# A change to a kernel

A Trainium2 kernel in raw Bass. Each change is traced through the code before it is run; then its result is given, and at the end why.

## The inputs

From the reference program:

~~~python
kernel_name = 'mk_xattn_ffn_d2_seqx_r8_3fcbf3'
~~~

The reference program's inputs, by name, type and shape:

~~~text
x: float32 [8, 128, 512]
ctx_4096: float32 [8, 128, 512]
mask_BxSxS2_bk0: bool [8, 128, 128]
L0_xattn_position_bias: float32 [32, 128, 128]
L0_xattn_ln_weight: float32 [512]
L0_xattn_w_q: float32 [4096, 512]
L0_xattn_w_k: float32 [4096, 512]
L0_xattn_w_v: float32 [4096, 512]
L0_xattn_w_out: float32 [512, 4096]
L0_ffn_weight: float32 [512, 512]
L1_xattn_Wq: float32 [512, 512]
L1_xattn_Wk: float32 [512, 128]
L1_xattn_Wv: float32 [512, 128]
L1_xattn_Wo: float32 [512, 512]
L1_ffn_lora_A: float32 [8, 16, 512]
L1_ffn_lora_B: float32 [8, 512, 16]
L1_ffn_W: float32 [512, 512]
L1_ffn_bias: float32 [512]
L1_ffn_lora_weights: float32 [8]
~~~

## The kernel

This version passes the check below. Parts that the changes do not touch are left out, as marked.

~~~python
from contextlib import ExitStack
import concourse.bass as bass
from concourse import mybir
F32 = mybir.dt.float32
F32R = mybir.dt.float32r
BF16 = mybir.dt.bfloat16
F16 = mybir.dt.float16
U8 = mybir.dt.uint8
U32 = mybir.dt.uint32
ALU = mybir.AluOpType
ACT = mybir.ActivationFunctionType
AX_X = mybir.AxisListType.X
P = 128
B = 8
TOK = B * P
D = 512
DC = D // P
H0 = 32
GH = 2
G = H0 // GH
PAIRS = B // 2
U = 2 * GH
UC = U * P
STEPS = G * PAIRS
PER_LOOP = 2 * PAIRS
LOOPS = STEPS // PER_LOOP
HALF = TOK // 2
WCOLS = DC * GH * P
EPS = 1e-5
NEG = 1e30
QMAX = 127.0
ROUND = 1.5 * 2.0 ** 23
H1, HD1, KVH = 32, 16, 8
HPC = P // HD1
SCALE1 = float(HD1) ** -0.5
LORA_SCALE = 2.0
TINY = 1e-30
def wait(eng, sem, count):
    if isinstance(count, int) and count <= 0:
        return
    eng.wait_ge(sem, count)
def build_program(nc, x, ctxT, w0, pos_bias, mask, lnw, ffn_w, wq1, wkv1, wo1, lora_a,
                  lora_b, lora_w, w1T, bias1, out):
    with ExitStack() as whole:
        def sem(name):
            return whole.enter_context(nc.semaphore(name))
        def psum(name):
            return whole.enter_context(nc.psum_tensor(name, [P, UC], F32))
        def sb(name, shape, dt, stack=whole):
            return stack.enter_context(nc.sbuf_tensor(name, shape, dt))
        banks = [psum(f"bank{i}") for i in range(8)]
        pQ, pK, pV, pS, pT, pA = banks[:6]
        pY = banks[6:]
        ident = sb("ident", [P, P], F32)
        identb = sb("identb", [P, P], BF16)
        y = sb("y", [P, B, D], F32)
        cT = [sb(f"cT_{n}", [P, DC, TOK], F32R) for n in ("hi", "lo")]
        craw = sb("craw", [P, 2, DC, HALF], F32)
        wscale = sb("wscale", [P, DC], F32)
        winv = sb("winv", [P, DC], F32)
        mhalf = sb("mhalf", [P, B], F32)
        loraw = sb("loraw", [P, 1], F32)
        wv0 = [sb(f"wv0_{n}", [P, DC, GH * P], F32R) for n in ("hi", "lo")]
        def bank_of(b):
            return banks[3 + b % 2]
        l0 = ExitStack()
        def s0(name, shape, dt):
            return sb(name, shape, dt, l0)
        wv = [wv0, [s0(f"wv1_{n}", [P, DC, GH * P], F32R) for n in ("hi", "lo")]]
        xT = [s0(f"xT_{n}", [P, DC, TOK], F32R) for n in ("hi", "lo")]
        wq = [s0(f"wq_{n}", [P, GH, DC, P], F32R) for n in ("hi", "lo")]
        wk = [s0(f"wk_{n}", [P, GH, DC, P], F32R) for n in ("hi", "lo")]
        wo = [[s0(f"wo{i}_{n}", [P, GH, D], F32R) for n in ("hi", "lo")] for i in range(2)]
        raw = {m: s0(f"raw_{m}", [P, WCOLS], F32) for m in "qkvo"}
        qT = s0("qT", [P, GH, TOK], F32)
        kT = s0("kT", [P, GH, TOK], F32)
        V = s0("V", [P, B, GH * P], F32)
        pb = [s0(f"pb{i}", [P, GH, P], F32) for i in range(2)]
        mb = s0("mb", [P, B, P], F32)
        seen = s0("seen", [P, B], F32)
        comb = s0("comb", [P, 2, GH, P], F32)
        S = s0("S", [P, 2, GH, P], F32)
        Pr = s0("Pr", [P, U, P], F32)
        PT = s0("PT", [P, UC], F32)
        aT = [s0(f"aT_{n}", [P, U, P], F32R) for n in ("hi", "lo")]
        nmax = s0("nmax", [P, U], F32)
        ssum = s0("ssum", [P, U], F32)
        rsum = s0("rsum", [P, U], F32)
        hx = [craw[:, i].rearrange("p c n -> p (c n)").rearrange("p (b n) -> p b n", b=4)
                                                for i in range(2)]
        mask8 = s0("mask8", [P, B, P], U8)
        lnwb, square = Pr[:, :, :].rearrange("p u n -> p (u n)"), PT
        st6 = s0("st6", [P, B, 6], F32)
        mv = s0("mv", [P, B, 2], F32)
        ve = s0("ve", [P, B], F32)
        rs = s0("rs", [P, B], F32)
        ms = s0("ms", [P, B], F32)
        mse = s0("mse", [P, B], F32)
        r2 = s0("r2", [P, B], F32)
        w_in = {m: sem(f"w_in_{m}") for m in "qkvo"}
        pb_in = [sem(f"pb_in{i}") for i in range(2)]
        c_in = [sem(f"c_in{i}") for i in range(2)]
        x_in = [sem(f"x_in{i}") for i in range(2)]
        mask_in, lnw_in = sem("mask_in"), sem("lnw_in")
        split = {m: sem(f"split_{m}") for m in "qkvo"}
        w_hi = sem("w_hi")
        hi0, c_split = sem("hi0"), sem("c_split")
        half_set, ident0, ident_done = sem("half_set"), sem("ident0"), sem("ident_done")
        mb_done, stat_done, aggr_done, ve_done = sem("mb_done"), sem("stat_done"), sem("aggr_done"), sem("ve_done")
        rs_done, h_done, sq_done, mse_done = sem("rs_done"), sem("h_done"), sem("sq_done"), sem("mse_done")
        r2_done, xn_done, xt_done = sem("r2_done"), sem("xn_done"), sem("xt_done")
        xhi_done, x_split, y_init = sem("xhi_done"), sem("x_split"), sem("y_init")
        q_done, k_done, v_done = sem("q_done"), sem("k_done"), sem("v_done")
        q_out, k_out, v_out = sem("q_out"), sem("k_out"), sem("v_out")
        comb_done, sc_done, biased, maxed = sem("comb_done"), sem("sc_done"), sem("biased"), sem("maxed")
# ... lines 116 to 157 left out
        big_raw = craw[:, 1]
        wkv1s = wv[0]
        SC, PTB, OB, M = banks[0:2], banks[2:4], banks[4:6], banks[6:8]
        ffn_in, small_in, loraw_in, bias_in = sem("ffn_in"), sem("small_in"), sem("loraw_in"), sem("bias_in")
        wq1_in, wo1_in, w1_in = sem("wq1_in"), sem("wo1_in"), sem("w1_in")
        wmax_done, chain, pchain = sem("wmax_done"), sem("chain"), sem("pchain")
        kd_in = sem("kd_in0"), sem("kd_in1")
        lora_done, w1_merged, wq_chain = sem("lora_done"), sem("w1_merged"), sem("wq_chain")
# ... lines 166 to 178 left out
        MISC = ("ffn_transpose", "ffn_product", "transpose", "q_product", "o_transpose", "wo_product", "w1_product")
        UNITS = 2 * DC
        ALL_UNITS = UNITS * B
# ... lines 182 to 211 left out
        def copied_by_dve(n):
            return n % 4 == 3
        block = whole.enter_context(nc.Block())
        def stat_cols(item):
            return slice(item[1] % 2, item[1] % 2 + 1) if item[2] == 2 else slice(0, 2)
        def is_last(it):
            return isinstance(it, int) and it == LOOPS - 1
        def steps(eng, step):
            for u in range(PER_LOOP):
                step(0, u)
            with eng.Fori(1, LOOPS - 1) as it:
                for u in range(PER_LOOP):
                    step(it, u)
            for u in range(PER_LOOP):
                step(LOOPS - 1, u)
        def qk_task(u):
            s = u % PAIRS
            return s % 2, (1 if s < 2 else 0)
        @block.sync
        def _(sp):
            def load(m, g, count):
                wait(sp, split[m], count)
                src = w0[bass.ds(g * 4 + "qkvo".index(m), 1)].rearrange("a p n -> p (a n)")
                sp.dma_start(raw[m][:, :], src).then_inc(w_in[m], 16)
            load("k", 0, 0)
            sp.dma_start(craw[:, 0], ctxT[:, 0]).then_inc(c_in[0], 16)
            load("v", 0, 0)
            sp.dma_start(craw[:, 1], ctxT[:, 1]).then_inc(c_in[1], 16)
            for i in range(2):
                sp.dma_start(y[:, 4 * i:4 * i + 4, :], x[4 * i:4 * i + 4].rearrange("b p d -> p b d"))\
                    .then_inc(x_in[i], 16)
            load("q", 0, 0)
            sp.dma_start(lnwb, lnw.partition_broadcast(P)).then_inc(lnw_in, 16)
            sp.dma_start(mask8[:, :, :].bitcast(U32), mask.rearrange("b p k -> p b k")).then_inc(mask_in, 16)
            sp.dma_start(pb[0][:, :, :], pos_bias[0]).then_inc(pb_in[0], 16)
            load("o", 0, 0)
            load("v", 1, 1)
            sp.wait_ge(xt_done, B)
            sp.dma_start(wkv_raw, wkv1.rearrange("p c n -> p (c n)")).then_inc(small_in, 16)
            sp.dma_start(la, lora_a).then_inc(small_in, 16)
            sp.dma_start(lb, lora_b).then_inc(small_in, 16)
            sp.dma_start(loraw[:, :], lora_w).then_inc(loraw_in, 16)
            sp.dma_start(big_raw, ffn_w).then_inc(ffn_in, 16)
            def group(it, par):
                g = it * 2 + par
                if not is_last(it):
                    load("v", g + 2, g + 2)
                if not (is_last(it) and par == 1):
                    load("q", g + 1, 2 * (g + 1))
                    load("k", g + 1, 2 * (g + 1))
                    load("o", g + 1, g + 1)
                    wait(sp, comb_done, PAIRS * g)
                    sp.dma_start(pb[1 - par][:, :, :],
                                 pos_bias[bass.ds(g + 1, 1)].rearrange("a p h k -> p (a h) k"))\
                        .then_inc(pb_in[1 - par], 16)
# ... lines 267 to 273 left out
            for w, names, landed in ((wq1, "qk", wq1_in), (wo1, "vo", wo1_in)):
                for i, m in enumerate(names):
                    sp.wait_ge(split[m], 2 * G if w is wq1 else G)
                    sp.dma_start(raw[m][:, :].rearrange("p (c n) -> p c n", c=2), w[:, 2 * i:2 * i + 2]).then_inc(landed, 16)
            sp.wait_ge(wT_done, DC)
            sp.dma_start(big_raw, w1T).then_inc(w1_in, 16)
            sp.wait_ge(q_done, STEPS)
            sp.dma_start(biasb[:, :], bias1.partition_broadcast(P)).then_inc(bias_in, 16)
            sp.wait_ge(k1_split, 2)
            sp.wait_ge(zeroed, 1)
# ... lines 284 to 299 left out
        def _(pool):
            pool.memset(ident[:, :], 0.0).then_inc(ident0, 1)
            pool.memset(mhalf[:, :], -0.5).then_inc(half_set, 1)
            pool.wait_ge(ident0, 1)
            pool.affine_select(out=ident[:, :], in_=ident[:, :], compare_op=ALU.not_equal, fill=1.0,
                               base=0, pattern=[[-1, P]], channel_multiplier=1).then_inc(ident_done, 1)
            pool.wait_ge(half_set, 1)
            pool.wait_ge(ident_done, 1)
            pool.tensor_copy(identb[:, :], ident[:, :]).then_inc(ident_done, 1)
            for half in range(2):
                tiles = slice(4 * half, 4 * half + 4)
                pool.wait_ge(ve_done, half + 1)
                pool.tensor_tensor(rs[:, tiles], ve[:, tiles], mhalf[:, tiles], ALU.pow).then_inc(rs_done, 1)
                for i in range(4):
                    b = 4 * half + i
                    pool.wait_ge(h_done, b + 1)
                    pool.tensor_tensor(y[:, b, :], y[:, b, :], hx[half][:, i, :], ALU.add).then_inc(y_init, 1)
                pool.wait_ge(mse_done, half + 1)
                pool.tensor_tensor(r2[:, tiles], mse[:, tiles], mhalf[:, tiles], ALU.pow).then_inc(r2_done, 1)
            pool.wait_ge(mb_done, 1)
            def step(it, u):
                t, par, s = it * PER_LOOP + u, u // PAIRS, u % PAIRS
                if s == 0:
                    wait(pool, pb_in[par], 16 * (it + 1))
                wait(pool, biased, t)
                pool.tensor_tensor(comb[:, :, :, :],
                                   pb[par][:, :, :].unsqueeze(1).to_broadcast([P, 2, GH, P]),
                                   mb[:, 2 * s:2 * s + 2, :].unsqueeze(2).to_broadcast([P, 2, GH, P]),
                                   ALU.add).then_inc(comb_done, 1)
            steps(pool, step)
            pool.wait_ge(v_done, STEPS)
            pool.memset(ones[:, :], 1.0).then_inc(pchain, 1)
            pool.wait_ge(wmax_done, 1)
            for c in range(DC):
                pool.tensor_tensor(wsdiag[:, c * P:(c + 1) * P], ident[:, :], wscale[:, c:c + 1].to_broadcast([P, P]),
                                   ALU.mult).then_inc(diag_done, 1)
            pool.wait_ge(kv_done, 4)
            for c in cT:
                pool.memset(c[:, :, :].bitcast(F32), 0.0).then_inc(pchain, 1)
            pool.wait_ge(pchain, 3)
            pool.sem_inc(zeroed, 1)
            n = 0
            for item in plan:
                kind = item[0]
                if kind == "stats":
                    n += 1
                    cols = stat_cols(item)
                    pool.wait_ge(ve1_done, n)
                    pool.tensor_tensor(rs1[item[2]][:, cols], ve1[item[2]][:, cols], mhalf[:, cols], ALU.pow)\
                        .then_inc(rs1_done, 1)
                elif kind == "ffn_product":
                    b = item[1]
                    pool.wait_ge(o16_done, b + 1)
                    pool.tensor_tensor(y[:, b, :], y[:, b, :], o16[:, b % 2, :], ALU.add).then_inc(x2_done, 1)
                elif kind == "norm3":
                    b = item[1]
                    wait(pool, bias_in, 16)
                    pool.wait_ge(hC_done, b + 1)
                    pool.tensor_tensor(y[:, b, :], y[:, b, :], biasb[:, :], ALU.add).then_inc(bias_added, 1)
        @block.scalar
        def _(act):
            def copy(dst, src, done):
                act.activation(dst, src, ACT.Copy).then_inc(done, 1)
            def evac_qk(done, n, bank, dst, h, half, said):
                wait(act, done, n)
                copy(dst[:, h, half * HALF:(half + 1) * HALF], bank[:, :], said)
            def evac_v(n, s):
                wait(act, v_done, n)
                copy(V[:, 2 * s:2 * s + 2, :], pV[:, :].rearrange("p (b n) -> p b n", b=2), v_out)
            act.wait_ge(w_in["k"], 16)
            copy(flat4(wk[0]), raw["k"][:, :], hi0)
            act.wait_ge(c_in[0], 16)
            copy(cT[0][:, :, 0:HALF], craw[:, 0], hi0)
            act.wait_ge(w_in["v"], 16)
            copy(flat3(wv[0][0]), raw["v"][:, :], hi0)
            act.wait_ge(c_in[1], 16)
            copy(cT[0][:, :, HALF:TOK], craw[:, 1], hi0)
            evac_qk(k_done, 1, pK, kT, 0, 0, k_out)
            evac_qk(k_done, 2, pK, kT, 1, 0, k_out)
            act.wait_ge(w_in["q"], 16)
            copy(flat4(wq[0]), raw["q"][:, :], hi0)
            act.wait_ge(w_in["o"], 16)
            copy(flat3(wo[0][0]), raw["o"][:, :], hi0)
            evac_v(1, 0)
            evac_v(2, 1)
            evac_v(3, 2)
            evac_v(4, 3)
            for half in range(2):
                for i in range(4):
                    b = 4 * half + i
                    act.wait_ge(h_done, b + 1)
                    wait(act, sq_done, b)
                    act.activation(square[:, :], hx[half][:, i, :], ACT.Square, accum_out=ms[:, b:b + 1])\
                        .then_inc(sq_done, 1)
                if half == 1:
                    act.wait_ge(w_in["v"], 32)
                    copy(flat3(wv[1][0]), raw["v"][:, :], hi0)
                for i in range(4):
                    b = 4 * half + i
                    act.wait_ge(xt_done, b + 1)
                    copy(xT[0][:, :, b * P:(b + 1) * P], bank_of(b)[:, :].rearrange("p (c n) -> p c n", c=DC), xhi_done)
                if half == 0:
                    evac_qk(q_done, 1, pQ, qT, 0, 0, q_out)
                    evac_qk(q_done, 2, pQ, qT, 1, 0, q_out)
            def step(it, u):
                t, s = it * PER_LOOP + u, u % PAIRS
                wait(act, maxed, t + 1)
                for i in range(U):
                    act.activation(Pr[:, i, :], S[:, i // GH, i % GH, :], ACT.Exp, bias=nmax[:, i:i + 1],
                                   accum_out=ssum[:, i:i + 1]).then_inc(exp_done, 1)
                h, half = qk_task(u)
                if not (is_last(it) and u >= PER_LOOP - 2):
                    evac_qk(q_done, t + 3, pQ, qT, h, half, q_out)
                    evac_qk(k_done, t + 3, pK, kT, h, half, k_out)
                elif s == 2:
                    for i in range(2):
                        act.wait_ge(kv_done, i + 1)
                        copy(k1T[0][:, i * HALF:(i + 1) * HALF], banks[i][:, :], k1_hi)
                else:
                    for i in range(2):
                        act.wait_ge(kv_done, i + 3)
                        copy(v1T[:, i * HALF:(i + 1) * HALF], banks[i][:, :], v1_out)
                wait(act, t_done, t + 1)
                copy(PT[:, :], pT[:, :], pt_out)
                wait(act, o_done, t)
                wait(act, pv_done, t + 1)
                copy(aT[0][:, :, :], pA[:, :].rearrange("p (u n) -> p u n", u=U), ahi_done)
                if not (is_last(it) and u >= PAIRS):
                    evac_v(t + 5, s)
                else:
                    act.wait_ge(wT_done, s + 1)
                    copy(ffnT[:, s, :], pV[:, :], wT_out)
                    if s == 0:
                        act.wait_ge(small_in, 48)
                        act.wait_ge(v_done, STEPS)
                        copy(flat3(wkv1s[0]), wkv_raw, wkv_hi)
                    if s == 2:
                        act.wait_ge(wq1_in, 32)
                        act.wait_ge(q_done, STEPS)
                        for i, m in enumerate("qk"):
                            copy(wq1s[0][:, 2 * i:2 * i + 2, :], raw[m][:, :].rearrange("p (c n) -> p c n", c=2), wq1_hi)
# ... lines 441 to 485 left out
        def _(pe):
            TERMS = [(0, 0), (0, 1), (1, 0)]
            def project(bank, w, acts, h, half, done):
                n = 0
                for a, b in TERMS:
                    for c in range(DC):
                        mm = pe.matmul(bank[:, :], w[a][:, h, c, :], acts[b][:, c, half * HALF:(half + 1) * HALF],
                                       start=(n == 0), stop=(n == 3 * DC - 1))
                        n += 1
                mm.then_inc(done, 1)
            def v_part(par, s, todo):
                for n in todo:
                    i, k = divmod(n, 3 * DC)
                    (a, w), c = TERMS[k // DC], k % DC
                    b = 2 * s + i
                    mm = pe.matmul(pV[:, i * GH * P:(i + 1) * GH * P], cT[a][:, c, b * P:(b + 1) * P],
                                   wv[par][w][:, c, :], start=(k == 0), stop=(k == 3 * DC - 1))
                return mm
            pe.wait_ge(split["k"], 2)
            pe.wait_ge(c_split, 1)
            project(pK, wk, cT, 0, 0, k_done)
            pe.wait_ge(k_out, 1)
            project(pK, wk, cT, 1, 0, k_done)
            pe.wait_ge(split["v"], 1)
            for s in range(PAIRS):
                if s == 2:
                    pe.wait_ge(c_split, 2)
                wait(pe, v_out, s)
                v_part(0, s, range(6 * DC)).then_inc(v_done, 1)
            pe.wait_ge(ident_done, 1)
            for half in range(2):
                for i in range(4):
                    b = 4 * half + i
                    pe.wait_ge(xn_done, b + 1)
                    wait(pe, x_split, b - 1)
                    for c in range(DC):
                        mm = pe.transpose(bank_of(b)[:, c * P:(c + 1) * P], hx[half][:, i, c * P:(c + 1) * P], ident[:, :])
                    mm.then_inc(xt_done, 1)
                if half == 0:
                    pe.wait_ge(split["q"], 2)
                    pe.wait_ge(x_split, 4)
                    project(pQ, wq, xT, 0, 0, q_done)
                    pe.wait_ge(q_out, 1)
                    project(pQ, wq, xT, 1, 0, q_done)
            def step(it, u):
                t, par, s = it * PER_LOOP + u, u // PAIRS, u % PAIRS
                g = it * 2 + par
                last = is_last(it)
                n = min(t + 2, STEPS) if isinstance(t, int) else t + 2
                wait(pe, q_out, n)
                wait(pe, k_out, n)
                wait(pe, biased, t)
                if isinstance(it, int) and t == 0:
                    pe.wait_ge(x_split, B)
                for i in range(U):
                    b, h = 2 * s + i // GH, i % GH
# ... lines 542 to 544 left out
                if not (last and u >= PER_LOOP - 2):
                    h, half = qk_task(u)
                    if s >= 2:
                        wait(pe, split["q"], 2 * (g + 1) + h + 1)
                        wait(pe, split["k"], 2 * (g + 1) + h + 1)
                    project(pQ, wq, xT, h, half, q_done)
                    project(pK, wk, cT, h, half, k_done)
                else:
                    pe.wait_ge(wkv_split, 1)
                    for i in range(2):
                        if s == 2:
                            pe.wait_ge(q_out if i == 0 else k_out, STEPS)
                        else:
                            pe.wait_ge(k1_split, i + 1)
# ... lines 559 to 570 left out
                if has_v:
                    if s == 0:
                        wait(pe, split["v"], g + 2)
                    wait(pe, v_out, t + 4)
                    v_part(1 - par, s, range(8))
                else:
                    if s == 0:
                        pe.wait_ge(wmax_done, 2)
                        pe.wait_ge(v_out, STEPS)
                    wait(pe, wT_out, s)
                    for o in range(DC):
# ... lines 582 to 718 left out
        def _(dve):
            def sub_hi(dst, src, hi, done, n=1):
                dve.tensor_tensor(dst, src, hi.bitcast(F32), ALU.subtract).then_inc(done, n)
            dve.wait_ge(hi0, 1)
            sub_hi(flat4(wk[1]), raw["k"][:, :], flat4(wk[0]), split["k"], 2)
            dve.wait_ge(hi0, 2)
            sub_hi(cT[1][:, :, 0:HALF], craw[:, 0], cT[0][:, :, 0:HALF], c_split)
            dve.wait_ge(hi0, 3)
            sub_hi(flat3(wv[0][1]), raw["v"][:, :], flat3(wv[0][0]), split["v"])
            dve.wait_ge(hi0, 4)
            sub_hi(cT[1][:, :, HALF:TOK], craw[:, 1], cT[0][:, :, HALF:TOK], c_split)
            for half in range(2):
                tiles = slice(4 * half, 4 * half + 4)
                dve.wait_ge(x_in[half], 16)
                for b in range(4 * half, 4 * half + 4):
                    dve.bn_stats(st6[:, b, :], y[:, b, :]).then_inc(stat_done, 1)
                for b in range(4 * half, 4 * half + 4):
                    dve.wait_ge(stat_done, b + 1)
                    dve.bn_aggr(mv[:, b, :], st6[:, b, :]).then_inc(aggr_done, 1)
                dve.wait_ge(aggr_done, 4 * half + 4)
                dve.tensor_scalar(ve[:, tiles], mv[:, tiles, 1], EPS, None, ALU.add).then_inc(ve_done, 1)
                if half == 0:
                    dve.wait_ge(hi0, 5)
                    sub_hi(flat4(wq[1]), raw["q"][:, :], flat4(wq[0]), split["q"], 2)
                dve.wait_ge(rs_done, half + 1)
                dve.wait_ge(c_split, half + 1)
                for i in range(4):
                    b = 4 * half + i
                    dve.tensor_scalar(hx[half][:, i, :], y[:, b, :], mv[:, b, 0:1], rs[:, b:b + 1],
                                      ALU.subtract, ALU.mult).then_inc(h_done, 1)
                if half == 0:
                    dve.wait_ge(mask_in, 16)
                    dve.tensor_reduce(seen[:, :], mask8[:, :, :], AX_X, ALU.max).then_inc(mb_done, 1)
                    dve.tensor_scalar(mb[:, :, :], mask8[:, :, :], NEG, -NEG, ALU.mult, ALU.add).then_inc(mb_done, 1)
                    dve.wait_ge(hi0, 6)
                    sub_hi(flat3(wo[0][1]), raw["o"][:, :], flat3(wo[0][0]), split["o"])
                dve.wait_ge(sq_done, 4 * half + 4)
                dve.tensor_scalar(mse[:, tiles], ms[:, tiles], 1.0 / D, EPS, ALU.mult, ALU.add).then_inc(mse_done, 1)
                dve.wait_ge(r2_done, half + 1)
                dve.wait_ge(lnw_in, 16)
                dve.wait_ge(y_init, 4 * half + 4)
                for i in range(4):
                    b = 4 * half + i
                    dve.scalar_tensor_tensor(hx[half][:, i, :], hx[half][:, i, :], r2[:, b:b + 1], lnwb,
                                             ALU.mult, ALU.mult).then_inc(xn_done, 1)
                for i in range(4):
                    b = 4 * half + i
                    dve.wait_ge(xhi_done, b + 1)
                    sub_hi(xT[1][:, :, b * P:(b + 1) * P], bank_of(b)[:, :].rearrange("p (c n) -> p c n", c=DC),
                           xT[0][:, :, b * P:(b + 1) * P], x_split)
            dve.wait_ge(hi0, 7)
            sub_hi(flat3(wv[1][1]), raw["v"][:, :], flat3(wv[1][0]), split["v"])
            dve.wait_ge(ffn_in, 16)
            dve.tensor_reduce(winv[:, :], big_raw, AX_X, ALU.max, apply_absolute_value=True).then_inc(wq_chain, 1)
            dve.wait_ge(wq_chain, 1)
            dve.tensor_scalar(wscale[:, :], winv[:, :], 1.0 / QMAX, TINY, ALU.mult, ALU.max).then_inc(wmax_done, 1)
            dve.wait_ge(wmax_done, 1)
            dve.reciprocal(winv[:, :], wscale[:, :]).then_inc(wq_chain, 1)
            dve.wait_ge(wq_chain, 2)
            for c in range(DC):
                dve.tensor_scalar(big_raw[:, c, :], big_raw[:, c, :], winv[:, c:c + 1], ROUND, ALU.mult, ALU.add)\
                    .then_inc(wq_chain, 1)
            dve.wait_ge(wq_chain, 2 + DC)
            dve.tensor_scalar(big_raw, big_raw, ROUND, None, ALU.subtract).then_inc(wmax_done, 1)
            def add_y(o_count, s, i):
                wait(dve, o_done, o_count)
                b = 2 * s + i
                dve.tensor_tensor(y[:, b, :], pY[i][:, :], y[:, b, :], ALU.add).then_inc(y_added, 1)
            def step(it, u):
                t, par, s = it * PER_LOOP + u, u // PAIRS, u % PAIRS
# ... lines 789 to 793 left out
                dve.tensor_tensor(S[:, :, :, :], pS[:, :].rearrange("p (b h n) -> p b h n", b=2, h=GH),
                                  comb[:, :, :, :], ALU.add).then_inc(biased, 1)
                wait(dve, biased, t + 1)
                dve.tensor_reduce(nmax[:, :], S[:, :, :, :].rearrange("p b h n -> p (b h) n"), AX_X, ALU.max,
                                  negate=True).then_inc(maxed, 1)
                if not (isinstance(t, int) and t == 0):
                    for i in range(2):
                        add_y(t, (s - 1) % PAIRS, i)
                wait(dve, exp_done, U * t + U)
                dve.reciprocal(rsum[:, :], ssum[:, :]).then_inc(recip_done, 1)
                wait(dve, recip_done, t + 1)
                dve.tensor_tensor(rsum[:, :].rearrange("p (b h) -> p b h", b=2),
                                  rsum[:, :].rearrange("p (b h) -> p b h", b=2),
                                  seen[:, 2 * s:2 * s + 2].unsqueeze(2).to_broadcast([P, 2, GH]),
                                  ALU.mult).then_inc(rsum_done, 1)
                wait(dve, rsum_done, t + 1)
                dve.tensor_tensor(Pr[:, :, :], Pr[:, :, :], rsum[:, :].unsqueeze(2).to_broadcast([P, U, P]),
                                  ALU.mult).then_inc(normed, 1)
                def split_whole(m, dst, count, hi_count):
                    wait(dve, w_in[m], 16 * count)
                    dve.tensor_copy(flat3(dst[0]), raw[m][:, :]).then_inc(w_hi, 1)
                    wait(dve, w_hi, hi_count)
                    sub_hi(flat3(dst[1]), raw[m][:, :], flat3(dst[0]), split[m])
                if s == 0 and not last:
                    wait(dve, v_done, t + 4)
                    split_whole("v", wv[par], g + 3, 6 * g + 1)
                if s in (1, 2) and not (last and par == 1):
                    h = s - 1
                    wait(dve, q_done, t + 2)
                    wait(dve, k_done, t + 2)
                    for m, w in (("q", wq), ("k", wk)):
                        wait(dve, w_in[m], 16 * (g + 2))
                        dve.tensor_copy(w[0][:, h].rearrange("p c n -> p (c n)"),
                                        raw[m][:, h * D:(h + 1) * D]).then_inc(w_hi, 1)
                    base = (6 * g if not last else 6 * g - 1) + (1 if h == 0 else 3)
                    for j, (m, w) in enumerate((("q", wq), ("k", wk))):
# ... lines 830 to 834 left out
                    split_whole("o", wo[1 - par], g + 2, (6 * g if not last else 6 * g - 1) + 6)
                wait(dve, ahi_done, t + 1)
                sub_hi(aT[1][:, :, :], pA[:, :].rearrange("p (u n) -> p u n", u=U), aT[0][:, :, :], a_split)
                if last and par == 1 and s == 0:
                    dve.wait_ge(wkv_hi, 1)
                    sub_hi(flat3(wkv1s[1]), wkv_raw, flat3(wkv1s[0]), wkv_split)
                if last and par == 1 and s == 2:
# ... lines 842 to 853 left out
            def link(ins):
                links[0] += 1
                ins.then_inc(chain, 1)
                dve.wait_ge(chain, links[0])
            stats_at = 0
            his = 0
            for item in plan:
# ... lines 861 to 865 left out
                if kind == "stats":
# ... lines 867 to 883 left out
                    cols = stat_cols(item)
                    dve.tensor_scalar(ve1[w][:, cols], mv1[w][:, cols, 1], EPS, None, ALU.add).then_inc(ve1_done, 1)
                elif kind in ("quant", "norm2", "norm3"):
                    w = ("quant", "norm2", "norm3").index(kind)
                    before = {"quant": ("stats", n, 0), "norm2": ("stats", n, 1), "norm3": ("stats", n, 2)}[kind]
                    dve.wait_ge(rs1_done, 1 + [i for i in plan if i[0] == "stats"].index(before))
                    for b in ((n,) if w == 2 else (2 * n, 2 * n + 1)):
                        h = (hA[:, b % 2, :], hB[:, b % 2, :], hC[:, :])[w]
# ... lines 892 to 975 left out
def flat3(w):
    return w[:, :, :].rearrange("p a n -> p (a n)")
def flat4(w):
    return w[:, :, :, :].rearrange("p a b n -> p (a b n)")
def kernel(**inputs):
# ... lines 981 to 984 left out
    def by_head(w):
        return w.reshape(G, GH, P, DC, P).transpose(0, 4, 1, 3, 2).reshape(G, P, WCOLS)
    wv = a["L0_xattn_w_v"].reshape(G, GH * P, DC, P).transpose(0, 3, 2, 1).reshape(G, P, WCOLS)
    wo = a["L0_xattn_w_out"].reshape(D, G, GH, P).transpose(1, 3, 2, 0).reshape(G, P, WCOLS)
    def rows(w):
        return w.reshape(DC, P, -1).transpose(1, 0, 2)
# ... lines 991 to 1010 left out
    for name, v in arrays.items():
        v = np.ascontiguousarray(v)
        sent[f"in_{name}"] = v
        aps.append(nc.dram_tensor(f"in_{name}", v.shape, mybir.dt.from_np(v.dtype), kind="ExternalInput").ap())
    aps.append(nc.dram_tensor("out_x", (B, P, D), F32, kind="ExternalOutput").ap())
# ... lines 1016 to 1019 left out
~~~

## The check

Each version is built for the chip and then run in the instruction-level simulator with its race detector on. The run must end, and the outputs must be finite and agree with the reference within bounds. A version can fail by a data race, a semaphore race, a deadlock, NaN or inf, wrong values, a read of memory that it has not written, or a refusal by the build. The simulator fills memory that was never written with NaN and refuses most reads of bytes that still belong to an earlier tile.

## Change 1, to the kernel above

~~~diff
--- before.py
+++ after.py
@@ -62,7 +62,7 @@
         loraw = sb("loraw", [P, 1], F32)
         wv0 = [sb(f"wv0_{n}", [P, DC, GH * P], F32R) for n in ("hi", "lo")]
         def bank_of(b):
-            return banks[3 + b % 2]
+            return banks[3 + b % 3]
         l0 = ExitStack()
         def s0(name, shape, dt):
             return sb(name, shape, dt, l0)
@@ -86,28 +86,31 @@
         nmax = s0("nmax", [P, U], F32)
         ssum = s0("ssum", [P, U], F32)
         rsum = s0("rsum", [P, U], F32)
-        hx = [craw[:, i].rearrange("p c n -> p (c n)").rearrange("p (b n) -> p b n", b=4)
-                                                for i in range(2)]
+        def tiles4(flat):
+            return flat.rearrange("p (b n) -> p b n", b=4)
+        hx = [tiles4(qT[:, :, :].rearrange("p h n -> p (h n)")), tiles4(craw[:, 0].rearrange("p c n -> p (c n)"))]
+        xn = [tiles4(V[:, :, :].rearrange("p b n -> p (b n)")), tiles4(craw[:, 1].rearrange("p c n -> p (c n)"))]
         mask8 = s0("mask8", [P, B, P], U8)
-        lnwb, square = Pr[:, :, :].rearrange("p u n -> p (u n)"), PT
+        lnwb = Pr[:, :, :].rearrange("p u n -> p (u n)")
         st6 = s0("st6", [P, B, 6], F32)
         mv = s0("mv", [P, B, 2], F32)
         ve = s0("ve", [P, B], F32)
         rs = s0("rs", [P, B], F32)
-        ms = s0("ms", [P, B], F32)
+        rve = s0("rve", [P, B], F32)
+        vn = s0("vn", [P, B], F32)
         mse = s0("mse", [P, B], F32)
         r2 = s0("r2", [P, B], F32)
         w_in = {m: sem(f"w_in_{m}") for m in "qkvo"}
         pb_in = [sem(f"pb_in{i}") for i in range(2)]
-        c_in = [sem(f"c_in{i}") for i in range(2)]
-        x_in = [sem(f"x_in{i}") for i in range(2)]
+        c_in = [sem(f"c_in{i}") for i in range(4)]
+        x_in = [sem(f"x_in{i}") for i in range(4)]
         mask_in, lnw_in = sem("mask_in"), sem("lnw_in")
         split = {m: sem(f"split_{m}") for m in "qkvo"}
         w_hi = sem("w_hi")
-        hi0, c_split = sem("hi0"), sem("c_split")
+        hi0, c_hi, c_split = sem("hi0"), sem("c_hi"), sem("c_split")
         half_set, ident0, ident_done = sem("half_set"), sem("ident0"), sem("ident_done")
         mb_done, stat_done, aggr_done, ve_done = sem("mb_done"), sem("stat_done"), sem("aggr_done"), sem("ve_done")
-        rs_done, h_done, sq_done, mse_done = sem("rs_done"), sem("h_done"), sem("sq_done"), sem("mse_done")
+        rs_done, h_done, rve_done, mse_done = sem("rs_done"), sem("h_done"), sem("rve_done"), sem("mse_done")
         r2_done, xn_done, xt_done = sem("r2_done"), sem("xn_done"), sem("xt_done")
         xhi_done, x_split, y_init = sem("xhi_done"), sem("x_split"), sem("y_init")
         q_done, k_done, v_done = sem("q_done"), sem("k_done"), sem("v_done")
@@ -227,26 +230,37 @@
         def qk_task(u):
             s = u % PAIRS
             return s % 2, (1 if s < 2 else 0)
+        def c_part(i):
+            return slice(2 * (i % 2), 2 * (i % 2) + 2), slice(i // 2 * HALF, (i // 2 + 1) * HALF)
         @block.sync
         def _(sp):
             def load(m, g, count):
                 wait(sp, split[m], count)
                 src = w0[bass.ds(g * 4 + "qkvo".index(m), 1)].rearrange("a p n -> p (a n)")
                 sp.dma_start(raw[m][:, :], src).then_inc(w_in[m], 16)
+            def load_x(i):
+                sp.dma_start(y[:, 2 * i:2 * i + 2, :], x[2 * i:2 * i + 2].rearrange("b p d -> p b d")).then_inc(x_in[i], 16)
+            def load_c(i):
+                chunks = slice(2 * (i % 2), 2 * (i % 2) + 2)
+                sp.dma_start(craw[:, i // 2, chunks], ctxT[:, i // 2, chunks]).then_inc(c_in[i], 16)
+            load_x(0)
+            load_x(1)
             load("k", 0, 0)
-            sp.dma_start(craw[:, 0], ctxT[:, 0]).then_inc(c_in[0], 16)
+            load_c(0)
+            load_c(1)
+            sp.dma_start(lnwb, lnw.partition_broadcast(P)).then_inc(lnw_in, 16)
             load("v", 0, 0)
-            sp.dma_start(craw[:, 1], ctxT[:, 1]).then_inc(c_in[1], 16)
-            for i in range(2):
-                sp.dma_start(y[:, 4 * i:4 * i + 4, :], x[4 * i:4 * i + 4].rearrange("b p d -> p b d"))\
-                    .then_inc(x_in[i], 16)
+            load_x(2)
+            load_x(3)
             load("q", 0, 0)
-            sp.dma_start(lnwb, lnw.partition_broadcast(P)).then_inc(lnw_in, 16)
+            load_c(2)
+            load_c(3)
             sp.dma_start(mask8[:, :, :].bitcast(U32), mask.rearrange("b p k -> p b k")).then_inc(mask_in, 16)
             sp.dma_start(pb[0][:, :, :], pos_bias[0]).then_inc(pb_in[0], 16)
             load("o", 0, 0)
             load("v", 1, 1)
             sp.wait_ge(xt_done, B)
+            sp.wait_ge(y_init, B)
             sp.dma_start(wkv_raw, wkv1.rearrange("p c n -> p (c n)")).then_inc(small_in, 16)
             sp.dma_start(la, lora_a).then_inc(small_in, 16)
             sp.dma_start(lb, lora_b).then_inc(small_in, 16)
@@ -306,17 +320,21 @@
             pool.wait_ge(half_set, 1)
             pool.wait_ge(ident_done, 1)
             pool.tensor_copy(identb[:, :], ident[:, :]).then_inc(ident_done, 1)
-            for half in range(2):
+            def powers(half):
                 tiles = slice(4 * half, 4 * half + 4)
                 pool.wait_ge(ve_done, half + 1)
                 pool.tensor_tensor(rs[:, tiles], ve[:, tiles], mhalf[:, tiles], ALU.pow).then_inc(rs_done, 1)
-                for i in range(4):
-                    b = 4 * half + i
-                    pool.wait_ge(h_done, b + 1)
-                    pool.tensor_tensor(y[:, b, :], y[:, b, :], hx[half][:, i, :], ALU.add).then_inc(y_init, 1)
                 pool.wait_ge(mse_done, half + 1)
                 pool.tensor_tensor(r2[:, tiles], mse[:, tiles], mhalf[:, tiles], ALU.pow).then_inc(r2_done, 1)
-            pool.wait_ge(mb_done, 1)
+            def start_y(tiles):
+                for b in tiles:
+                    pool.wait_ge(h_done, b + 1)
+                    pool.tensor_tensor(y[:, b, :], y[:, b, :], hx[b // 4][:, b % 4, :], ALU.add).then_inc(y_init, 1)
+            powers(0)
+            start_y((0, 1))
+            powers(1)
+            start_y(range(2, B))
+            pool.wait_ge(mb_done, 2)
             def step(it, u):
                 t, par, s = it * PER_LOOP + u, u // PAIRS, u % PAIRS
                 if s == 0:
@@ -366,41 +384,41 @@
             def evac_v(n, s):
                 wait(act, v_done, n)
                 copy(V[:, 2 * s:2 * s + 2, :], pV[:, :].rearrange("p (b n) -> p b n", b=2), v_out)
+            def hi_c(i):
+                act.wait_ge(c_in[i], 16)
+                chunks, cols = c_part(i)
+                copy(cT[0][:, chunks, cols], craw[:, i // 2, chunks], c_hi)
+            def hi_x(b):
+                act.wait_ge(xt_done, b + 1)
+                copy(xT[0][:, :, b * P:(b + 1) * P], bank_of(b)[:, :].rearrange("p (c n) -> p c n", c=DC), xhi_done)
             act.wait_ge(w_in["k"], 16)
             copy(flat4(wk[0]), raw["k"][:, :], hi0)
-            act.wait_ge(c_in[0], 16)
-            copy(cT[0][:, :, 0:HALF], craw[:, 0], hi0)
+            hi_c(0)
+            hi_c(1)
             act.wait_ge(w_in["v"], 16)
             copy(flat3(wv[0][0]), raw["v"][:, :], hi0)
-            act.wait_ge(c_in[1], 16)
-            copy(cT[0][:, :, HALF:TOK], craw[:, 1], hi0)
+            for b in range(4):
+                hi_x(b)
+            act.wait_ge(w_in["q"], 16)
+            copy(flat4(wq[0]), raw["q"][:, :], hi0)
             evac_qk(k_done, 1, pK, kT, 0, 0, k_out)
             evac_qk(k_done, 2, pK, kT, 1, 0, k_out)
-            act.wait_ge(w_in["q"], 16)
-            copy(flat4(wq[0]), raw["q"][:, :], hi0)
+            hi_c(2)
+            hi_c(3)
+            act.wait_ge(xt_done, 4)
+            evac_v(1, 0)
+            evac_v(2, 1)
+            act.wait_ge(y_init, 4)
+            evac_qk(q_done, 1, pQ, qT, 0, 0, q_out)
+            evac_qk(q_done, 2, pQ, qT, 1, 0, q_out)
+            for b in range(4, B):
+                hi_x(b)
+            evac_v(3, 2)
+            evac_v(4, 3)
+            act.wait_ge(w_in["v"], 32)
+            copy(flat3(wv[1][0]), raw["v"][:, :], hi0)
             act.wait_ge(w_in["o"], 16)
             copy(flat3(wo[0][0]), raw["o"][:, :], hi0)
-            evac_v(1, 0)
-            evac_v(2, 1)
-            evac_v(3, 2)
-            evac_v(4, 3)
-            for half in range(2):
-                for i in range(4):
-                    b = 4 * half + i
-                    act.wait_ge(h_done, b + 1)
-                    wait(act, sq_done, b)
-                    act.activation(square[:, :], hx[half][:, i, :], ACT.Square, accum_out=ms[:, b:b + 1])\
-                        .then_inc(sq_done, 1)
-                if half == 1:
-                    act.wait_ge(w_in["v"], 32)
-                    copy(flat3(wv[1][0]), raw["v"][:, :], hi0)
-                for i in range(4):
-                    b = 4 * half + i
-                    act.wait_ge(xt_done, b + 1)
-                    copy(xT[0][:, :, b * P:(b + 1) * P], bank_of(b)[:, :].rearrange("p (c n) -> p c n", c=DC), xhi_done)
-                if half == 0:
-                    evac_qk(q_done, 1, pQ, qT, 0, 0, q_out)
-                    evac_qk(q_done, 2, pQ, qT, 1, 0, q_out)
             def step(it, u):
                 t, s = it * PER_LOOP + u, u % PAIRS
                 wait(act, maxed, t + 1)
@@ -501,32 +519,36 @@
                     mm = pe.matmul(pV[:, i * GH * P:(i + 1) * GH * P], cT[a][:, c, b * P:(b + 1) * P],
                                    wv[par][w][:, c, :], start=(k == 0), stop=(k == 3 * DC - 1))
                 return mm
+            def transpose_x(half):
+                for i in range(4):
+                    b = 4 * half + i
+                    pe.wait_ge(xn_done, b + 1)
+                    wait(pe, x_split, b - 2)
+                    for c in range(DC):
+                        mm = pe.transpose(bank_of(b)[:, c * P:(c + 1) * P], xn[half][:, i, c * P:(c + 1) * P], ident[:, :])
+                    mm.then_inc(xt_done, 1)
+            def first_v(s):
+                wait(pe, v_out, s)
+                v_part(0, s, range(6 * DC)).then_inc(v_done, 1)
+            pe.wait_ge(ident_done, 1)
+            transpose_x(0)
             pe.wait_ge(split["k"], 2)
-            pe.wait_ge(c_split, 1)
+            pe.wait_ge(c_split, 2)
             project(pK, wk, cT, 0, 0, k_done)
             pe.wait_ge(k_out, 1)
             project(pK, wk, cT, 1, 0, k_done)
             pe.wait_ge(split["v"], 1)
-            for s in range(PAIRS):
-                if s == 2:
-                    pe.wait_ge(c_split, 2)
-                wait(pe, v_out, s)
-                v_part(0, s, range(6 * DC)).then_inc(v_done, 1)
-            pe.wait_ge(ident_done, 1)
-            for half in range(2):
-                for i in range(4):
-                    b = 4 * half + i
-                    pe.wait_ge(xn_done, b + 1)
-                    wait(pe, x_split, b - 1)
-                    for c in range(DC):
-                        mm = pe.transpose(bank_of(b)[:, c * P:(c + 1) * P], hx[half][:, i, c * P:(c + 1) * P], ident[:, :])
-                    mm.then_inc(xt_done, 1)
-                if half == 0:
-                    pe.wait_ge(split["q"], 2)
-                    pe.wait_ge(x_split, 4)
-                    project(pQ, wq, xT, 0, 0, q_done)
-                    pe.wait_ge(q_out, 1)
-                    project(pQ, wq, xT, 1, 0, q_done)
+            first_v(0)
+            pe.wait_ge(split["q"], 2)
+            pe.wait_ge(x_split, 4)
+            project(pQ, wq, xT, 0, 0, q_done)
+            first_v(1)
+            pe.wait_ge(q_out, 1)
+            project(pQ, wq, xT, 1, 0, q_done)
+            transpose_x(1)
+            pe.wait_ge(c_split, 4)
+            first_v(2)
+            first_v(3)
             def step(it, u):
                 t, par, s = it * PER_LOOP + u, u // PAIRS, u % PAIRS
                 g = it * 2 + par
@@ -719,67 +741,85 @@
         def _(dve):
             def sub_hi(dst, src, hi, done, n=1):
                 dve.tensor_tensor(dst, src, hi.bitcast(F32), ALU.subtract).then_inc(done, n)
-            dve.wait_ge(hi0, 1)
-            sub_hi(flat4(wk[1]), raw["k"][:, :], flat4(wk[0]), split["k"], 2)
-            dve.wait_ge(hi0, 2)
-            sub_hi(cT[1][:, :, 0:HALF], craw[:, 0], cT[0][:, :, 0:HALF], c_split)
-            dve.wait_ge(hi0, 3)
-            sub_hi(flat3(wv[0][1]), raw["v"][:, :], flat3(wv[0][0]), split["v"])
-            dve.wait_ge(hi0, 4)
-            sub_hi(cT[1][:, :, HALF:TOK], craw[:, 1], cT[0][:, :, HALF:TOK], c_split)
-            for half in range(2):
-                tiles = slice(4 * half, 4 * half + 4)
-                dve.wait_ge(x_in[half], 16)
+            def lo_c(i):
+                dve.wait_ge(c_hi, i + 1)
+                chunks, cols = c_part(i)
+                sub_hi(cT[1][:, chunks, cols], craw[:, i // 2, chunks], cT[0][:, chunks, cols], c_split)
+            def stats(half):
                 for b in range(4 * half, 4 * half + 4):
+                    if b % 2 == 0:
+                        dve.wait_ge(x_in[b // 2], 16)
                     dve.bn_stats(st6[:, b, :], y[:, b, :]).then_inc(stat_done, 1)
                 for b in range(4 * half, 4 * half + 4):
                     dve.wait_ge(stat_done, b + 1)
                     dve.bn_aggr(mv[:, b, :], st6[:, b, :]).then_inc(aggr_done, 1)
+                tiles = slice(4 * half, 4 * half + 4)
                 dve.wait_ge(aggr_done, 4 * half + 4)
                 dve.tensor_scalar(ve[:, tiles], mv[:, tiles, 1], EPS, None, ALU.add).then_inc(ve_done, 1)
-                if half == 0:
-                    dve.wait_ge(hi0, 5)
-                    sub_hi(flat4(wq[1]), raw["q"][:, :], flat4(wq[0]), split["q"], 2)
+                dve.wait_ge(ve_done, half + 1)
+                dve.reciprocal(rve[:, tiles], ve[:, tiles]).then_inc(rve_done, 1)
+                dve.wait_ge(rve_done, 2 * half + 1)
+                dve.tensor_tensor(vn[:, tiles], mv[:, tiles, 1], rve[:, tiles], ALU.mult).then_inc(rve_done, 1)
+                dve.wait_ge(rve_done, 2 * half + 2)
+                dve.tensor_scalar(mse[:, tiles], vn[:, tiles], EPS, None, ALU.add).then_inc(mse_done, 1)
+            def layernorm(half):
                 dve.wait_ge(rs_done, half + 1)
-                dve.wait_ge(c_split, half + 1)
-                for i in range(4):
-                    b = 4 * half + i
-                    dve.tensor_scalar(hx[half][:, i, :], y[:, b, :], mv[:, b, 0:1], rs[:, b:b + 1],
+                for b in range(4 * half, 4 * half + 4):
+                    dve.tensor_scalar(hx[half][:, b % 4, :], y[:, b, :], mv[:, b, 0:1], rs[:, b:b + 1],
                                       ALU.subtract, ALU.mult).then_inc(h_done, 1)
-                if half == 0:
-                    dve.wait_ge(mask_in, 16)
-                    dve.tensor_reduce(seen[:, :], mask8[:, :, :], AX_X, ALU.max).then_inc(mb_done, 1)
-                    dve.tensor_scalar(mb[:, :, :], mask8[:, :, :], NEG, -NEG, ALU.mult, ALU.add).then_inc(mb_done, 1)
-                    dve.wait_ge(hi0, 6)
-                    sub_hi(flat3(wo[0][1]), raw["o"][:, :], flat3(wo[0][0]), split["o"])
-                dve.wait_ge(sq_done, 4 * half + 4)
-                dve.tensor_scalar(mse[:, tiles], ms[:, tiles], 1.0 / D, EPS, ALU.mult, ALU.add).then_inc(mse_done, 1)
+            def rmsnorm(half):
                 dve.wait_ge(r2_done, half + 1)
                 dve.wait_ge(lnw_in, 16)
-                dve.wait_ge(y_init, 4 * half + 4)
-                for i in range(4):
-                    b = 4 * half + i
-                    dve.scalar_tensor_tensor(hx[half][:, i, :], hx[half][:, i, :], r2[:, b:b + 1], lnwb,
+                for b in range(4 * half, 4 * half + 4):
+                    dve.wait_ge(h_done, b + 1)
+                    dve.scalar_tensor_tensor(xn[half][:, b % 4, :], hx[half][:, b % 4, :], r2[:, b:b + 1], lnwb,
                                              ALU.mult, ALU.mult).then_inc(xn_done, 1)
-                for i in range(4):
-                    b = 4 * half + i
+            def lo_x(half):
+                for b in range(4 * half, 4 * half + 4):
                     dve.wait_ge(xhi_done, b + 1)
                     sub_hi(xT[1][:, :, b * P:(b + 1) * P], bank_of(b)[:, :].rearrange("p (c n) -> p c n", c=DC),
                            xT[0][:, :, b * P:(b + 1) * P], x_split)
-            dve.wait_ge(hi0, 7)
-            sub_hi(flat3(wv[1][1]), raw["v"][:, :], flat3(wv[1][0]), split["v"])
-            dve.wait_ge(ffn_in, 16)
-            dve.tensor_reduce(winv[:, :], big_raw, AX_X, ALU.max, apply_absolute_value=True).then_inc(wq_chain, 1)
-            dve.wait_ge(wq_chain, 1)
-            dve.tensor_scalar(wscale[:, :], winv[:, :], 1.0 / QMAX, TINY, ALU.mult, ALU.max).then_inc(wmax_done, 1)
-            dve.wait_ge(wmax_done, 1)
-            dve.reciprocal(winv[:, :], wscale[:, :]).then_inc(wq_chain, 1)
-            dve.wait_ge(wq_chain, 2)
-            for c in range(DC):
-                dve.tensor_scalar(big_raw[:, c, :], big_raw[:, c, :], winv[:, c:c + 1], ROUND, ALU.mult, ALU.add)\
-                    .then_inc(wq_chain, 1)
-            dve.wait_ge(wq_chain, 2 + DC)
-            dve.tensor_scalar(big_raw, big_raw, ROUND, None, ALU.subtract).then_inc(wmax_done, 1)
+            stats(0)
+            dve.wait_ge(hi0, 1)
+            sub_hi(flat4(wk[1]), raw["k"][:, :], flat4(wk[0]), split["k"], 2)
+            layernorm(0)
+            rmsnorm(0)
+            lo_c(0)
+            lo_c(1)
+            stats(1)
+            dve.wait_ge(hi0, 2)
+            sub_hi(flat3(wv[0][1]), raw["v"][:, :], flat3(wv[0][0]), split["v"])
+            lo_x(0)
+            dve.wait_ge(c_split, 2)
+            layernorm(1)
+            dve.wait_ge(hi0, 3)
+            sub_hi(flat4(wq[1]), raw["q"][:, :], flat4(wq[0]), split["q"], 2)
+            lo_c(2)
+            lo_c(3)
+            dve.wait_ge(c_split, 4)
+            rmsnorm(1)
+            dve.wait_ge(mask_in, 16)
+            dve.tensor_reduce(seen[:, :], mask8[:, :, :], AX_X, ALU.max).then_inc(mb_done, 1)
+            dve.tensor_scalar(mb[:, :, :], mask8[:, :, :], NEG, -NEG, ALU.mult, ALU.add).then_inc(mb_done, 1)
+            lo_x(1)
+            def split_more():
+                dve.wait_ge(hi0, 4)
+                sub_hi(flat3(wv[1][1]), raw["v"][:, :], flat3(wv[1][0]), split["v"])
+                dve.wait_ge(hi0, 5)
+                sub_hi(flat3(wo[0][1]), raw["o"][:, :], flat3(wo[0][0]), split["o"])
+            def round_ffn():
+                dve.wait_ge(ffn_in, 16)
+                dve.tensor_reduce(winv[:, :], big_raw, AX_X, ALU.max, apply_absolute_value=True).then_inc(wq_chain, 1)
+                dve.wait_ge(wq_chain, 1)
+                dve.tensor_scalar(wscale[:, :], winv[:, :], 1.0 / QMAX, TINY, ALU.mult, ALU.max).then_inc(wmax_done, 1)
+                dve.wait_ge(wmax_done, 1)
+                dve.reciprocal(winv[:, :], wscale[:, :]).then_inc(wq_chain, 1)
+                dve.wait_ge(wq_chain, 2)
+                for c in range(DC):
+                    dve.tensor_scalar(big_raw[:, c, :], big_raw[:, c, :], winv[:, c:c + 1], ROUND, ALU.mult, ALU.add)\
+                        .then_inc(wq_chain, 1)
+                dve.wait_ge(wq_chain, 2 + DC)
+                dve.tensor_scalar(big_raw, big_raw, ROUND, None, ALU.subtract).then_inc(wmax_done, 1)
             def add_y(o_count, s, i):
                 wait(dve, o_done, o_count)
                 b = 2 * s + i
@@ -796,7 +836,9 @@
                 wait(dve, biased, t + 1)
                 dve.tensor_reduce(nmax[:, :], S[:, :, :, :].rearrange("p b h n -> p (b h) n"), AX_X, ALU.max,
                                   negate=True).then_inc(maxed, 1)
-                if not (isinstance(t, int) and t == 0):
+                if isinstance(t, int) and t == 0:
+                    split_more()
+                else:
                     for i in range(2):
                         add_y(t, (s - 1) % PAIRS, i)
                 wait(dve, exp_done, U * t + U)
@@ -835,6 +877,8 @@
                     split_whole("o", wo[1 - par], g + 2, (6 * g if not last else 6 * g - 1) + 6)
                 wait(dve, ahi_done, t + 1)
                 sub_hi(aT[1][:, :, :], pA[:, :].rearrange("p (u n) -> p u n", u=U), aT[0][:, :, :], a_split)
+                if isinstance(t, int) and t == 4:
+                    round_ffn()
                 if last and par == 1 and s == 0:
                     dve.wait_ge(wkv_hi, 1)
                     sub_hi(flat3(wkv1s[1]), wkv_raw, flat3(wkv1s[0]), wkv_split)
~~~

### Trace

**Step 1. Hunks in order.**
- `bank_of` cycles banks 3, 4, 5 instead of 3, 4.
- `hx` becomes `qT` (half 0) and `craw[:, 0]` (half 1). New `xn` is `V` and `craw[:, 1]`.
- `square` and `ms` go; `rve` and `vn` come. `c_in` and `x_in` grow to 4. `c_hi` and `rve_done` are added, `sq_done` goes.
- `c_part`; SP reorders its loads in quarters and adds `sp.wait_ge(y_init, B)`.
- Pool: `powers`, `start_y`, then `mb_done` 2.
- Act: `hi_c`, `hi_x`, new order, no Square.
- PE: `transpose_x(0)` moves first; Q and V are interleaved.
- DVE: split into helpers; `split_more` moves to t=0 and `round_ffn` to t=4; its `y_init` wait goes.

**Step 2. Shapes and space.** `qT` holds 2×1024 = 2048 floats and `V` 8×256 = 2048; each `craw` half holds 4×512 = 2048. All fit four 512-wide tiles. `c_part(0..3)` gives chunks 0:2, 2:4, 0:2, 2:4 with columns 0:512 twice, then 512:1024 twice. `load_c` uses the same chunks. The printed tensors added up:
- shared: 768 + y 16384 + cT 32768 + craw 16384 + small 68 + wv0 8192 = 74564;
- wv1 8192, xT 32768, wq and wk 16384, wo 16384, raw 16384: 164676;
- qT, kT, V 24576; pb 2048; mb 4096; seen 32; comb, S, Pr, PT 8192; aT 4096; statistics vectors 48; mask8 1024; st6 and mv 256; the rest 192: 209236.

That is 32 bytes above the old total and below about 208 KiB. Semaphores grow by five net, which is small.

**Step 3. Transpose banks.** Does tile b overwrite tile b-3 too early? The wait is `wait(pe, x_split, b - 2)`: b=3 needs 1, b=4 needs 2, b=7 needs 5. `x_split` = b-2 means tile b-3 has been subtracted, after its hi copy (`xhi_done`). pQ, pK and pV are banks 0 to 2, so nothing else is live in 3 to 5. Step 0 has `pe.wait_ge(x_split, B)` before the scores. Closed.

**Step 4. `hx[0]` in `qT`.** Layernorm(0) writes it; Pool and rmsnorm(0) read it. Act overwrites `qT[:, 0, 0:512]` after `act.wait_ge(y_init, 4)` and an earlier `xt_done` 4. Pool adds tiles 0, 1, then 2 to 7, so 4 means tiles 0..3 are read. `xt_done` 4 implies `xn_done` 4, so the DVE reads are finished. Closed for all later evacuations too.

**Step 5. `xn[0]` in `V`.** `evac_v(1, 0)` writes V tile 0 only after `act.wait_ge(xt_done, 4)`, when all four transposes have read. Closed.

**Step 6. `craw` reuse.** `hx[1]` goes to `craw[:, 0]` after `dve.wait_ge(c_split, 2)`; each lo subtraction waited `c_hi`, so Act's reads are over. `xn[1]` goes to `craw[:, 1]` after `c_split` 4. The ffn load into `craw[:, 1]` comes after `xt_done` 8. Could Pool still be reading `craw[:, 0]` when SP reloads it? `sp.wait_ge(y_init, B)` excludes that. The exact aliases of `wkv_raw`, `la`, `lb` are left out.

**Step 7. Statistics.** ms / D was mean(h²), h = (y-mean)·rs, hence var/(var+EPS). `vn = mv[...,1] * rve` with `rve = 1/ve` is that value, and EPS is added. The same-engine reads wait: `ve_done` half+1, `rve_done` 2·half+1, then 2·half+2, giving 1, 2 and 3, 4. Rmsnorm waits `h_done` b+1 before its read. `mv` is covered by `aggr_done`. Values hold.

**Step 8. The dropped `y_init` wait on DVE.** `add_y` at t=1 reads and writes `y`, which Pool wrote. What orders it? Pool issues all eight adds, then waits `mb_done` 2, then makes comb with `comb_done`. The Trainium skill says each Pool core finishes its share of N before starting N+1, and an instruction completes when all eight cores are done; comb's completion therefore covers the y adds. DVE reads `comb` at step 0; its wait line is left out, but the hunk does not touch it. `seen` and `mb`, now written late, are ordered by the same chain through `mb_done` 2. Pool's add of tile b waits `h_done` b+1, so it does not overwrite y before layernorm reads. Closed apart from that unseen line.

**Step 9. Start-up walk for deadlock.**
- DVE stats(0) needs x_in 0, 1. It gives `ve_done` 1 and `mse_done` 1; Pool gives `rs_done` 1 and `r2_done` 1. Split k needs hi0 1. Layernorm(0) and rmsnorm(0) run; `lnw_in` is issued with no wait.
- lo_c(0), lo_c(1) need c_hi 2, Act's second and third copies. stats(1) needs x_in 2, 3, issued before any SP wait. Split v needs hi0 2.
- lo_x(0): PE needs `x_split` 1 for b=3, given by the first lo_x. Act reaches `xhi_done` 4, then copies wq: hi0 3.
- Layernorm(1) needs `rs_done` 2, from powers(1) after start_y((0, 1)), which needs only h_done 2. Split q follows.
- PE: split k 2, c_split 2, K; k_out 1, K; V0; split q 2, x_split 4, Q0; V1 needs v_out 1.
- Act: k evacuations, hi_c(2), hi_c(3), then both V evacuations. PE issues V1 before waiting `q_out` 1, so v_done 2 arrives and Act reaches q.
- lo_c(2), lo_c(3) need c_hi 3, 4, reached after k_done 2. Rmsnorm(1) needs r2_done 2. Transpose_x(1) follows; b=7 needs x_split 5 from lo_x(1) after the mask work. The mask load is queued earlier.
- PE V2, V3 after c_split 4. No cycle.

**Step 10. Moved splits.** hi0 runs k1, v2, q3, wv1 4, wo 5; DVE's waits match. At t=0 Act has copied both before its step; `w_in["v"]` 32 needs SP's load after split v 1, reached early. In the same DVE step, `split_more` gives split v 2, SP loads v group 2 (w_in 48), and `split_whole("v", wv[0], 3, 1)` then proceeds. PE waits split v 2 before `v_part(1, ...)`. Split o reaches 1 in the same order, and `w_hi` is untouched.

**Step 11. `round_ffn` at t=4.** `steps` calls step(0, 4), so t is the int 4 and it runs once. `ffn_in` is issued before the SP groups. Its readers, Pool's `wmax_done` 1 and PE's 2, are in or after the last loop. The reads of its own results keep their waits.

**Step 12. Remaining.** `lnwb` lies on Pr: its last reader is rmsnorm(1), and Exp waits `maxed` 1, later in DVE order. PT loses the square write only. `ident_done` 1 precedes the first transpose.

**Step 13. Weighing.** No fault appears. The riskiest access is `add_y` on `y` without a direct `y_init` wait; it is carried by Pool's order and `comb_done`. The reuse of `craw[:, 0]` is held by `sp.wait_ge(y_init, B)`. The forecast is a pass, with some doubt for the unseen aliases.

Verdict before the run: it passes the check (chance of passing: 87 in 100).

### Result

The version passed the check.

## Why change 1 passed

A near version failed with a data race:

~~~text
RaceCondition: Single-core race (core 0)
READ(mb) without proper synchronization with prior op WRITE(mb) which is DVE instruction #53, but this READ is only synchronized with DVE instructions through #52.
Prior Instruction I-5566 : DVE TensorScalarPtr out=[dt.float32@mb_set:[[1024, 128], [1, 1024]]] in=[dt.uint8@mask8_set:[[1024, 128], [1, 1024]], 1000000000000000000000000000000, -1000000000000000000000000000000] op0=AluOpType.mult reverse0=False op1=AluOpType.add reverse1=False apply_transpose=False is_tensor_scalar_addr=False is_scalar_tensor_tensor=False is_tensor_tensor_scan=False negate_second_output=False  update:S[mb_done]++1
[cut]
~~~

From that version to this one:

~~~diff
--- before.py
+++ after.py
@@ -335,5 +335,5 @@
             powers(1)
             start_y(range(2, B))
-            pool.wait_ge(mb_done, 1)
+            pool.wait_ge(mb_done, 2)
             def step(it, u):
                 t, par, s = it * PER_LOOP + u, u // PAIRS, u % PAIRS
~~~

The easiest place to break is the mask bias. `mb_done` is raised twice: by the `tensor_reduce` into `seen`, then by the `tensor_scalar` into `mb`. Pool reads `mb` in `comb`, so only `pool.wait_ge(mb_done, 2)` names the write it needs.

The near version waited for 1. Counted along the new DVE order, 51 instructions end with `rmsnorm(1)`, the reduce is #52 and the write of `mb` is #53. The message says exactly that: synchronized "through #52", prior write #53.

The kernel before the change also had `pool.wait_ge(mb_done, 1)`. There both mask operations stood in half 0, ahead of the `mse` instruction. Pool's `pool.wait_ge(mse_done, half + 1)` therefore already placed it behind the `mb` write, since VectorE is a strict FIFO by the skill pages. The change moves the mask work behind every `h_done`, `mse_done` and `rs_done` increment, so that cover is gone.

`seen` has no Pool reader. A wrong result of the near version on a chip is not run; Pool might still arrive late enough there.

The trace in hindsight. The forecast was right. Step 8 holds the deciding fact, in one clause: "`seen` and `mb`, now written late, are ordered by the same chain through `mb_done` 2". It does not say why 1 sufficed before, and step 13 ranks `add_y` on `y` as riskiest instead. Recounted: 209236 bytes, 32 more than before, five more semaphores, `x_split` needs of 1, 2 and 5, and the `hi0` order 1 to 5 all agree with the code. Step 8 rested on the left-out DVE wait for `comb`, step 6 on left-out aliases of `wkv_raw`, `la` and `lb`; the pass settles both doubts for the simulator only.

To carry over. When a producer is moved later on its engine, recount each consumer's wait on a semaphore that several instructions raise; an old count may have been enough only because another wait on the same engine covered the later write.
